# Sharing the one-hot construction of the table lookups between VectorE and ScalarE

A Trainium2 kernel in raw Bass, reviewed for correctness before it was run.

## The reference

~~~python
import numpy as np
import jax
import jax.numpy as jnp
def _softmax(x, axis=-1):
    return jax.nn.softmax(x, axis=axis)
def _gelu(x):
    return jax.nn.gelu(x, approximate=True)
def _silu(x):
    return jax.nn.silu(x)
def _sigmoid(x):
    return jax.nn.sigmoid(x)
def _layernorm(x, axis=-1, eps=1e-05):
    m = jnp.mean(x, axis=axis, keepdims=True)
    v = jnp.var(x, axis=axis, keepdims=True)
    return (x - m) / jnp.sqrt(v + eps)
def _scatter_add(tgt, idx, src, axis=0):
    return tgt.at[idx].add(src)
def _segment_sum(src, seg, n):
    return jax.ops.segment_sum(src, seg, n)
kernel_name = 'mk_dlrm_tower_d1_rec_r8_7f6306'
def setup_inputs(seed: int=0):
    np.random.seed(seed)
    _w = jnp.asarray
    def _rec_inputs():
        import jax
        import jax.numpy as jnp
        _tk = jax.random.key(seed)
        ids = jnp.stack([jax.random.randint(jax.random.fold_in(_tk, 200 + f), (512,), 0, v, jnp.int32) for f, v in enumerate([125000, 1000, 12500, 12500, 12500, 1250, 1000, 12500, 12500, 1250, 12500, 12500, 1250, 12500, 1000, 1250, 1250, 1250, 1000, 1000, 1000, 1000, 1000, 1250, 1250, 1250])], axis=1)
        tbl_0 = 0.05 * jax.random.normal(jax.random.fold_in(_tk, 500 + 0), (125000, 128), jnp.float32)
        tbl_1 = 0.05 * jax.random.normal(jax.random.fold_in(_tk, 500 + 1), (1000, 128), jnp.float32)
        tbl_2 = 0.05 * jax.random.normal(jax.random.fold_in(_tk, 500 + 2), (12500, 128), jnp.float32)
        tbl_3 = 0.05 * jax.random.normal(jax.random.fold_in(_tk, 500 + 3), (12500, 128), jnp.float32)
        tbl_4 = 0.05 * jax.random.normal(jax.random.fold_in(_tk, 500 + 4), (12500, 128), jnp.float32)
        tbl_5 = 0.05 * jax.random.normal(jax.random.fold_in(_tk, 500 + 5), (1250, 128), jnp.float32)
        tbl_6 = 0.05 * jax.random.normal(jax.random.fold_in(_tk, 500 + 6), (1000, 128), jnp.float32)
        tbl_7 = 0.05 * jax.random.normal(jax.random.fold_in(_tk, 500 + 7), (12500, 128), jnp.float32)
        tbl_8 = 0.05 * jax.random.normal(jax.random.fold_in(_tk, 500 + 8), (12500, 128), jnp.float32)
        tbl_9 = 0.05 * jax.random.normal(jax.random.fold_in(_tk, 500 + 9), (1250, 128), jnp.float32)
        tbl_10 = 0.05 * jax.random.normal(jax.random.fold_in(_tk, 500 + 10), (12500, 128), jnp.float32)
        tbl_11 = 0.05 * jax.random.normal(jax.random.fold_in(_tk, 500 + 11), (12500, 128), jnp.float32)
        tbl_12 = 0.05 * jax.random.normal(jax.random.fold_in(_tk, 500 + 12), (1250, 128), jnp.float32)
        tbl_13 = 0.05 * jax.random.normal(jax.random.fold_in(_tk, 500 + 13), (12500, 128), jnp.float32)
        tbl_14 = 0.05 * jax.random.normal(jax.random.fold_in(_tk, 500 + 14), (1000, 128), jnp.float32)
        tbl_15 = 0.05 * jax.random.normal(jax.random.fold_in(_tk, 500 + 15), (1250, 128), jnp.float32)
        tbl_16 = 0.05 * jax.random.normal(jax.random.fold_in(_tk, 500 + 16), (1250, 128), jnp.float32)
        tbl_17 = 0.05 * jax.random.normal(jax.random.fold_in(_tk, 500 + 17), (1250, 128), jnp.float32)
        tbl_18 = 0.05 * jax.random.normal(jax.random.fold_in(_tk, 500 + 18), (1000, 128), jnp.float32)
        tbl_19 = 0.05 * jax.random.normal(jax.random.fold_in(_tk, 500 + 19), (1000, 128), jnp.float32)
        tbl_20 = 0.05 * jax.random.normal(jax.random.fold_in(_tk, 500 + 20), (1000, 128), jnp.float32)
        tbl_21 = 0.05 * jax.random.normal(jax.random.fold_in(_tk, 500 + 21), (1000, 128), jnp.float32)
        tbl_22 = 0.05 * jax.random.normal(jax.random.fold_in(_tk, 500 + 22), (1000, 128), jnp.float32)
        tbl_23 = 0.05 * jax.random.normal(jax.random.fold_in(_tk, 500 + 23), (1250, 128), jnp.float32)
        tbl_24 = 0.05 * jax.random.normal(jax.random.fold_in(_tk, 500 + 24), (1250, 128), jnp.float32)
        tbl_25 = 0.05 * jax.random.normal(jax.random.fold_in(_tk, 500 + 25), (1250, 128), jnp.float32)
        _rk = jax.random.fold_in(_tk, 7)
        r_dense_features = -0.000520686 + 1.00062 * jax.random.normal(jax.random.fold_in(_rk, 101), (512, 128), jnp.float32)
        W_top1 = 0.0405887 * jax.random.normal(jax.random.fold_in(_tk, 801), (607, 512), jnp.float32)
        W_top2 = 0.0441942 * jax.random.normal(jax.random.fold_in(_tk, 802), (512, 256), jnp.float32)
        W_top3 = 0.0625 * jax.random.normal(jax.random.fold_in(_tk, 803), (256, 1), jnp.float32)
        b_top1 = jnp.zeros((512,), jnp.float32)
        b_top2 = jnp.zeros((256,), jnp.float32)
        return (r_dense_features, ids, tbl_0, tbl_1, tbl_2, tbl_3, tbl_4, tbl_5, tbl_6, tbl_7, tbl_8, tbl_9, tbl_10, tbl_11, tbl_12, tbl_13, tbl_14, tbl_15, tbl_16, tbl_17, tbl_18, tbl_19, tbl_20, tbl_21, tbl_22, tbl_23, tbl_24, tbl_25, W_top1, b_top1, W_top2, b_top2, W_top3)
    r_dense_features, ids, tbl_0, tbl_1, tbl_2, tbl_3, tbl_4, tbl_5, tbl_6, tbl_7, tbl_8, tbl_9, tbl_10, tbl_11, tbl_12, tbl_13, tbl_14, tbl_15, tbl_16, tbl_17, tbl_18, tbl_19, tbl_20, tbl_21, tbl_22, tbl_23, tbl_24, tbl_25, W_top1, b_top1, W_top2, b_top2, W_top3 = _rec_inputs()
    def _L0_rec_setup():
        import jax, jax.numpy as jnp
        import numpy as np
        F = 26
        N = F + 1
        _TRIU_I, _TRIU_J = np.triu_indices(N, k=1)
        key = jax.random.key(seed)
        k1, k2 = jax.random.split(key)
        B, D = (2048, 128)
        dense_features = jax.random.normal(k1, (B, D), dtype=jnp.float32)
        sparse_features = jax.random.normal(k2, (B, F, D), dtype=jnp.float32)
        return {'dense_features': dense_features, 'sparse_features': sparse_features}
    _L0_rec_all = _L0_rec_setup()
    _L0_rec_in = {k: v for k, v in _L0_rec_all.items() if k in ()}
    del _L0_rec_all
    return {'r_dense_features': r_dense_features, 'ids': ids, 'tbl_0': tbl_0, 'tbl_1': tbl_1, 'tbl_2': tbl_2, 'tbl_3': tbl_3, 'tbl_4': tbl_4, 'tbl_5': tbl_5, 'tbl_6': tbl_6, 'tbl_7': tbl_7, 'tbl_8': tbl_8, 'tbl_9': tbl_9, 'tbl_10': tbl_10, 'tbl_11': tbl_11, 'tbl_12': tbl_12, 'tbl_13': tbl_13, 'tbl_14': tbl_14, 'tbl_15': tbl_15, 'tbl_16': tbl_16, 'tbl_17': tbl_17, 'tbl_18': tbl_18, 'tbl_19': tbl_19, 'tbl_20': tbl_20, 'tbl_21': tbl_21, 'tbl_22': tbl_22, 'tbl_23': tbl_23, 'tbl_24': tbl_24, 'tbl_25': tbl_25, 'W_top1': W_top1, 'b_top1': b_top1, 'W_top2': W_top2, 'b_top2': b_top2, 'W_top3': W_top3}
def reference(r_dense_features, ids, tbl_0, tbl_1, tbl_2, tbl_3, tbl_4, tbl_5, tbl_6, tbl_7, tbl_8, tbl_9, tbl_10, tbl_11, tbl_12, tbl_13, tbl_14, tbl_15, tbl_16, tbl_17, tbl_18, tbl_19, tbl_20, tbl_21, tbl_22, tbl_23, tbl_24, tbl_25, W_top1, b_top1, W_top2, b_top2, W_top3):
    import jax
    import jax.numpy as jnp
    def _L0_rec_ref(dense_features, sparse_features):
        import jax, jax.numpy as jnp
        import numpy as np
        F = 26
        N = F + 1
        _TRIU_I, _TRIU_J = np.triu_indices(N, k=1)
        combined = jnp.concatenate([dense_features[:, None, :], sparse_features], axis=1)
        interactions = jnp.einsum('bnd,bmd->bnm', combined, combined)
        interactions_flat = interactions[:, _TRIU_I, _TRIU_J]
        return jnp.concatenate([dense_features, interactions_flat], axis=1)
    e = jnp.stack([tbl_0[ids[:, 0]], tbl_1[ids[:, 1]], tbl_2[ids[:, 2]], tbl_3[ids[:, 3]], tbl_4[ids[:, 4]], tbl_5[ids[:, 5]], tbl_6[ids[:, 6]], tbl_7[ids[:, 7]], tbl_8[ids[:, 8]], tbl_9[ids[:, 9]], tbl_10[ids[:, 10]], tbl_11[ids[:, 11]], tbl_12[ids[:, 12]], tbl_13[ids[:, 13]], tbl_14[ids[:, 14]], tbl_15[ids[:, 15]], tbl_16[ids[:, 16]], tbl_17[ids[:, 17]], tbl_18[ids[:, 18]], tbl_19[ids[:, 19]], tbl_20[ids[:, 20]], tbl_21[ids[:, 21]], tbl_22[ids[:, 22]], tbl_23[ids[:, 23]], tbl_24[ids[:, 24]], tbl_25[ids[:, 25]]], axis=1)
    z = _L0_rec_ref(r_dense_features, e)
    z = z.reshape(z.shape[0], -1)
    h = jnp.concatenate([z, r_dense_features], axis=1)
    h = jnp.maximum(h @ W_top1 + b_top1, 0.0)
    h = jnp.maximum(h @ W_top2 + b_top2, 0.0)
    y = h @ W_top3
    return y
_drawn_inputs = setup_inputs
def setup_inputs(seed=0):
    import zlib
    import numpy as np
    out = dict(_drawn_inputs(seed))
    spreads = {'b_top1': (0.0, 0.1), 'b_top2': (0.0, 0.1)}
    factors = {}
    for name, (base, spread) in spreads.items():
        noise = np.random.default_rng([zlib.crc32(name.encode()), seed]).standard_normal(out[name].shape)
        drawn = base * np.exp(spread * noise) if base else spread * noise
        out[name] = jnp.asarray(drawn.astype(out[name].dtype))
    for name, factor in factors.items():
        out[name] = (out[name] * factor).astype(out[name].dtype)
    return out
~~~

## The kernel before

This version passed the check below.

~~~python
from contextlib import ExitStack
import concourse.bass as bass
from concourse import mybir
F32 = mybir.dt.float32
I32 = mybir.dt.int32
U32 = mybir.dt.uint32
F32R = mybir.dt.float32r
ALU = mybir.AluOpType
ACT = mybir.ActivationFunctionType
P = 128
B = 512
D = 128
F = 26
N = F + 1
TILES = B // P
H1, H2 = 512, 256
QUAD = 32
QUADS = P // QUAD
BLOCKS = P // QUADS
CHUNKS = 6
REPEAT = 2
ROWS = N + REPEAT
TABLE_ROWS = [125000, 1000, 12500, 12500, 12500, 1250, 1000, 12500, 12500, 1250, 12500, 12500, 1250,
              12500, 1000, 1250, 1250, 1250, 1000, 1000, 1000, 1000, 1000, 1250, 1250, 1250]
LOOKED_UP = 8
by_size = sorted(range(F), key=lambda f: TABLE_ROWS[f])
LOOKUPS = by_size[:LOOKED_UP]
GATHERED = by_size[LOOKED_UP:]
SLOT_TABLE = [None] + GATHERED + LOOKUPS
TURNED = 1 + len(GATHERED)
FULL = [TABLE_ROWS[f] // P for f in LOOKUPS]
LAST = [TABLE_ROWS[f] % P for f in LOOKUPS]
MAX_BLOCKS = max(FULL) + 1
SIZES = sorted(set(FULL))
PER_GROUP = 4
GROUPS = [list(range(a, min(a + PER_GROUP, TURNED))) for a in range(0, TURNED, PER_GROUP)]
NG = len(GROUPS)
FIRST_UNITS = []
for _j in range(max(NG, LOOKED_UP)):
    FIRST_UNITS += [("turn", 0, _j)] * (_j < NG) + [("look", _j)] * (_j < LOOKED_UP)
UNITS = FIRST_UNITS + [("turn", t, g) for t in range(1, TILES) for g in range(NG)]
FIRST_SLOT = [6, 12, 18, 0]
LATE_SLOT = 24
def product_rows():
    where = {}
    for q in range(QUADS):
        for c in range(CHUNKS):
            late = q == QUADS - 1 and c < N - LATE_SLOT
            m = LATE_SLOT + c if late else FIRST_SLOT[q] + c
            for n in range(m):
                where[c, QUAD * q + n] = (n, m)
            if late:
                for n in range(c):
                    where[c, QUAD * q + N + n] = (n, c)
    assert sorted(where.values()) == [(n, m) for n in range(N) for m in range(n + 1, N)]
    return where
def dlrm_tower(nc, dense, ids, ids_t, tables, w1, w2, small, out):
    with ExitStack() as ctx:
        def sb(name, shape, dt=F32):
            return ctx.enter_context(nc.sbuf_tensor(name, shape, dt))
        def psum(name, shape):
            return ctx.enter_context(nc.psum_tensor(name, shape, F32))
        def sem(name):
            return ctx.enter_context(nc.semaphore(name))
        idx = sb("idx", [P, TILES, F], I32)
        dense_rows = sb("dense_rows", [P, TILES, D])
        vecs = sb("vecs", [P, 2, TURNED, D])
        vecs_t = sb("vecs_t", [P, TILES, P, ROWS])
        dense_t = sb("dense_t", [P, TILES, P])
        ident = sb("ident", [P, P])
        w1_sb = sb("w1_sb", [P, 2 + CHUNKS, H1])
        w_dense = sb("w_dense", [P, H1])
        w2_sb = sb("w2_sb", [P, H1 // P, H2])
        small_sb = sb("small_sb", [P, 8])
        b1_col, b2_col, w3_col = small_sb[:, 0:4], small_sb[:, 4:6], small_sb[:, 6:8]
        prods = sb("prods", [P, TILES, CHUNKS, P])
        h1 = sb("h1", [P, 2, H1 // P, P])
        h2 = sb("h2", [P, 2, H2 // P, P])
        y_sb = sb("y_sb", [1, B])
        ids_all = sb("ids_all", [P, LOOKED_UP, B], I32)
        row_of = sb("row_of", [P, len(SIZES), MAX_BLOCKS])
        table = sb("table", [P, 2, MAX_BLOCKS, D])
        table_hi = sb("table_hi", [P, 2, MAX_BLOCKS, D], F32R)
        table_lo = sb("table_lo", [P, 2, MAX_BLOCKS, D], F32R)
        one_hot = sb("one_hot", [P, 2, MAX_BLOCKS, B], F32R)
        turned = [psum(f"turned{i}", [P, PER_GROUP, P]) for i in range(2)]
        gram = [psum(f"gram{i}", [P, BLOCKS, QUAD]) for i in range(2)]
        h1_ps = psum("h1_ps", [P, H1 // P, P])
        h2_ps = psum("h2_ps", [P, H1 // P, P])
        idx_in = sem("idx_in")
        dense_in = sem("dense_in")
        w_in = sem("w_in")
        ids_all_in = [sem(f"ids_all_in{j}") for j in range(LOOKED_UP)]
        table_in = [sem(f"table_in{i}") for i in range(2)]
        table_zero = sem("table_zero")
        rows_ok = sem("rows_ok")
        hi_ok = sem("hi_ok")
        lo_ok = sem("lo_ok")
        hot_ok = sem("hot_ok")
        look_ok = sem("look_ok")
        look_out = sem("look_out")
        gathered = [[sem(f"gathered{t}_{g}") for g in range(len(GROUPS))] for t in range(TILES)]
        ident_zero = sem("ident_zero")
        ident_ok = sem("ident_ok")
        prods_zero = sem("prods_zero")
        w_dense_ok = sem("w_dense_ok")
        turned_ok = sem("turned_ok")
        slots_out = sem("slots_out")
        extra_out = sem("extra_out")
        gram_ok = sem("gram_ok")
        prods_dve = sem("prods_dve")
        prods_act = sem("prods_act")
        h1_ok = sem("h1_ok")
        h1_out = sem("h1_out")
        h2_ok = sem("h2_ok")
        h2_out = sem("h2_out")
        y_ok = sem("y_ok")
        y_out = sem("y_out")
        stored = sem("stored")
        BY_ENGINE = 2 * (QUADS + 1)
        def copy_products(engine, copy, done, t, quads):
            engine.wait_ge(gram_ok, t + 1)
            for i, q in enumerate(quads):
                src = gram[t % 2][QUAD * q:QUAD * (q + 1), :, :]
                for k in [3, 0, 1, 2]:
                    copy(prods[QUAD * k:QUAD * k + ROWS, t, :, q::QUADS],
                         src[0:ROWS, :, FIRST_SLOT[k]:FIRST_SLOT[k] + CHUNKS]
                         .rearrange("p b c -> p c b")).then_inc(done, 1)
                engine.wait_ge(done, BY_ENGINE * t + (QUADS + 1) * i + 1)
                copy(prods[QUAD * 3:QUAD * 3 + N, t, 0:N - LATE_SLOT, q::QUADS],
                     src[0:N, :, LATE_SLOT:N].rearrange("p b c -> p c b")).then_inc(done, 1)
        block = ctx.enter_context(nc.Block())
        @block.sync
        def _(sp):
            sp.dma_start(idx[:], ids.rearrange("(t p) f -> p t f", p=P)).then_inc(idx_in, 16)
            def load_table(j):
                f, full, last = LOOKUPS[j], FULL[j], LAST[j]
                if j == 0:
                    sp.wait_ge(table_zero, 1)
                if j >= 2:
                    sp.wait_ge(lo_ok, j - 1)
                sp.dma_start(table[:, j % 2, 0:full, :],
                             tables[f][0:full * P, :].rearrange("(p c) d -> p c d", p=P))\
                    .then_inc(table_in[j % 2], 16)
                sp.dma_start(table[0:last, j % 2, full, :], tables[f][full * P:full * P + last, :])\
                    .then_inc(table_in[j % 2], 16)
                sp.dma_start(ids_all[:, j, :], ids_t[f:f + 1, :].to_broadcast([P, B]))\
                    .then_inc(ids_all_in[j], 16)
            load_table(0)
            sp.dma_start(dense_rows[:], dense.rearrange("(t p) d -> p t d", p=P)).then_inc(dense_in, 16)
            for j in range(1, LOOKED_UP):
                load_table(j)
            sp.dma_start(w1_sb[:], w1).then_inc(w_in, 16)
            sp.dma_start(w2_sb[:], w2).then_inc(w_in, 16)
            sp.dma_start(small_sb[:], small).then_inc(w_in, 16)
            sp.wait_ge(y_out, TILES)
            sp.dma_start(out.rearrange("b o -> o b"), y_sb[:]).then_inc(stored, 16)
            sp.wait_ge(stored, 16)
        @block.gpsimd
        def _(pool):
            nc.gpsimd.memset(ident[:], 0.0).then_inc(ident_zero, 1)
            pool.wait_ge(ident_zero, 1)
            nc.gpsimd.affine_select(out=ident[:], in_=ident[:], compare_op=ALU.not_equal, fill=1.0, base=0,
                                    pattern=[[-1, P]], channel_multiplier=1).then_inc(ident_ok, 1)
            nc.gpsimd.memset(table[:], 0.0).then_inc(table_zero, 1)
            for i, full in enumerate(SIZES):
                nc.gpsimd.iota(row_of[:, i, 0:full], pattern=[[1, full]], base=0, channel_multiplier=full,
                               allow_small_or_imprecise_dtypes=True).then_inc(rows_ok, 1)
                nc.gpsimd.iota(row_of[:, i, full:full + 1], pattern=[[1, 1]], base=full * P,
                               channel_multiplier=1,
                               allow_small_or_imprecise_dtypes=True).then_inc(rows_ok, 1)
            pool.wait_ge(idx_in, 16)
            for t in range(TILES):
                for g, slots in enumerate(GROUPS):
                    if t >= 2:
                        pool.wait_ge(turned_ok, NG * (t - 2) + g + 1)
                    for s in slots:
                        if s:
                            f = SLOT_TABLE[s]
                            nc.gpsimd.indirect_dma_start(
                                out=vecs[:, t % 2, s, :], out_offset=None, in_=tables[f],
                                in_offset=bass.IndirectOffsetOnAxis(
                                    ap=idx[:, t, f:f + 1].bitcast(U32), axis=0),
                            ).then_inc(gathered[t][g], 16)
        @block.tensor
        def _(pe):
            def mlp1(t):
                pe.wait_ge(prods_dve, BY_ENGINE * (t + 1))
                pe.wait_ge(prods_act, BY_ENGINE * (t + 1))
                if t == 0:
                    pe.wait_ge(w_in, 48)
                    pe.wait_ge(w_dense_ok, 1)
                if t >= 1:
                    pe.wait_ge(h1_out, 4 * t)
                for o in range(H1 // P):
                    cols = slice(o * P, (o + 1) * P)
                    nc.tensor.matmul(h1_ps[:, o, :], w_dense[:, cols], dense_t[:, t, :], start=True, stop=False)
                    for c in range(CHUNKS):
                        mm = nc.tensor.matmul(h1_ps[:, o, :], w1_sb[:, 2 + c, cols], prods[:, t, c, :],
                                              start=False, stop=(c == CHUNKS - 1))
                mm.then_inc(h1_ok, 1)
            def mlp2(t):
                pe.wait_ge(h1_out, 4 * (t + 1))
                if t >= 1:
                    pe.wait_ge(y_out, t)
                for o in range(H2 // P):
                    for c in range(H1 // P):
                        mm = nc.tensor.matmul(h2_ps[:, o, :], w2_sb[:, c, o * P:(o + 1) * P], h1[:, t % 2, c, :],
                                              start=(c == 0), stop=(c == H1 // P - 1))
                mm.then_inc(h2_ok, 1)
            def mlp3(t):
                pe.wait_ge(h2_out, 2 * (t + 1))
                for c in range(H2 // P):
                    mm = nc.tensor.matmul(h2_ps[0:1, 3, :], w3_col[:, c:c + 1], h2[:, t % 2, c, :],
                                          start=(c == 0), stop=(c == H2 // P - 1))
                mm.then_inc(y_ok, 1)
            def bank_free(k):
                if k < 2:
                    return
                before = UNITS[:k - 1]
                if before[-1][0] == "look":
                    pe.wait_ge(look_out, sum(u[0] == "look" for u in before))
                else:
                    pe.wait_ge(slots_out, sum(u[0] == "turn" for u in before))
            def turn(k, t, g):
                slots = GROUPS[g]
                pe.wait_ge(gathered[t][g], 16 * sum(s > 0 for s in slots))
                bank_free(k)
                for j, s in enumerate(slots):
                    mm = nc.tensor.transpose(turned[k % 2][:, j, :],
                                             vecs[:, t % 2, s, :] if s else dense_rows[:, t, :], ident[:])
                mm.then_inc(turned_ok, 1)
            def look_up(k, j):
                bank_free(k)
                pe.wait_ge(lo_ok, j + 1)
                for c in range(FULL[j] + 1):
                    rows = P if c < FULL[j] else LAST[j]
                    pe.wait_ge(hot_ok, sum(FULL[:j]) + j + c + 1)
                    for part in (table_hi, table_lo):
                        mm = nc.tensor.matmul(turned[k % 2].rearrange("p s r -> p (s r)"),
                                              part[0:rows, j % 2, c, :], one_hot[0:rows, j % 2, c, :],
                                              start=(c == 0 and part is table_hi),
                                              stop=(c == FULL[j] and part is table_lo))
                mm.then_inc(look_ok, 1)
            def products(t):
                pe.wait_ge(slots_out, NG * (t + 1))
                pe.wait_ge(extra_out, 2 * (t + 1))
                if t == 0:
                    pe.wait_ge(look_out, LOOKED_UP)
                if t >= 2:
                    pe.wait_ge(prods_dve, BY_ENGINE * (t - 1))
                    pe.wait_ge(prods_act, BY_ENGINE * (t - 1))
                for blk in range(BLOCKS):
                    for q in range(QUADS):
                        x = vecs_t[:, t, QUADS * blk + q, :]
                        mm = nc.tensor.matmul(gram[t % 2][QUAD * q:QUAD * q + ROWS, blk, 0:N], x[:, 0:ROWS],
                                              x[:, 0:N], start=True, stop=True)
                mm.then_inc(gram_ok, 1)
            pe.wait_ge(ident_ok, 1)
            pe.wait_ge(dense_in, 16)
            k = 0
            for unit in FIRST_UNITS:
                if unit[0] == "turn":
                    turn(k, *unit[1:])
                else:
                    look_up(k, unit[1])
                k += 1
            for t in range(TILES):
                products(t)
                if t + 1 < TILES:
                    for g in range(NG):
                        turn(k, t + 1, g)
                        k += 1
                if t >= 1:
                    mlp1(t - 1)
                if t >= 2:
                    mlp2(t - 2)
                    mlp3(t - 2)
            mlp1(TILES - 1)
            for t in range(TILES - 2, TILES):
                mlp2(t)
                mlp3(t)
        @block.vector
        def _(dve):
            def copy_y(t):
                dve.wait_ge(y_ok, t + 1)
                nc.vector.tensor_copy(y_sb[:, t * P:(t + 1) * P], h2_ps[0:1, 3, :]).then_inc(y_out, 1)
            nc.vector.memset(prods[:], 0.0).then_inc(prods_zero, 1)
            def make_one_hot(j):
                if j == 0:
                    dve.wait_ge(rows_ok, 2 * len(SIZES))
                dve.wait_ge(ids_all_in[j], 16)
                if j >= 2:
                    dve.wait_ge(look_ok, j - 1)
                for c in range(FULL[j] + 1):
                    at = row_of[:, SIZES.index(FULL[j]), c:c + 1]
                    nc.vector.tensor_scalar(one_hot[:, j % 2, c, :], ids_all[:, j, :], at, None,
                                            ALU.is_equal).then_inc(hot_ok, 1)
            def split_table(j):
                dve.wait_ge(hi_ok, j + 1)
                nb = FULL[j] + 1
                nc.vector.tensor_tensor(table_lo[:, j % 2, 0:nb, :], table[:, j % 2, 0:nb, :],
                                        table_hi[:, j % 2, 0:nb, :].bitcast(F32), ALU.subtract).then_inc(lo_ok, 1)
            turns = 0
            hot = 0
            for k, unit in enumerate(UNITS):
                if unit[0] == "look":
                    continue
                _, t, g = unit
                if t == 0 and hot < LOOKED_UP:
                    split_table(hot)
                    make_one_hot(hot)
                    hot += 1
                dve.wait_ge(turned_ok, turns + 1)
                slots = GROUPS[g]
                nc.vector.tensor_copy(
                    vecs_t[:, t, :, slots[0]:slots[-1] + 1].rearrange("d r s -> d s r"),
                    turned[k % 2][:, 0:len(slots), :]).then_inc(slots_out, 1)
                turns += 1
                if g < NG - 1:
                    continue
                while hot < LOOKED_UP:
                    split_table(hot)
                    make_one_hot(hot)
                    hot += 1
                if t == 0:
                    dve.wait_ge(w_in, 48)
                    nc.vector.tensor_tensor(w_dense[:], w1_sb[:, 0, :], w1_sb[:, 1, :], ALU.add)\
                        .then_inc(w_dense_ok, 1)
                    dve.wait_ge(prods_zero, 1)
                if t >= 1:
                    copy_products(dve, nc.vector.tensor_copy, prods_dve, t - 1, [0, 1])
                if t >= 3:
                    copy_y(t - 3)
            copy_products(dve, nc.vector.tensor_copy, prods_dve, TILES - 1, [0, 1])
            for t in range(TILES - 3, TILES):
                copy_y(t)
        @block.scalar
        def _(act):
            def relu1(t):
                if t == 0:
                    act.wait_ge(w_in, 48)
                if t >= 2:
                    act.wait_ge(h2_ok, t - 1)
                for o in range(H1 // P):
                    act.wait_ge(h1_ok, t + 1)
                    nc.scalar.activation(h1[:, t % 2, o, :], h1_ps[:, o, :], ACT.Relu,
                                         bias=b1_col[:, o:o + 1]).then_inc(h1_out, 1)
            def relu2(t):
                if t >= 2:
                    act.wait_ge(y_ok, t - 1)
                for o in range(H2 // P):
                    act.wait_ge(h2_ok, t + 1)
                    nc.scalar.activation(h2[:, t % 2, o, :], h2_ps[:, o, :], ACT.Relu,
                                         bias=b2_col[:, o:o + 1]).then_inc(h2_out, 1)
            def table_hi_part(j):
                nb = FULL[j] + 1
                act.wait_ge(table_in[j % 2], 32 * (j // 2 + 1))
                if j >= 2:
                    act.wait_ge(look_ok, j - 1)
                nc.scalar.copy(table_hi[:, j % 2, 0:nb, :], table[:, j % 2, 0:nb, :]).then_inc(hi_ok, 1)
            def slots_of_lookup(j):
                k = UNITS.index(("look", j))
                act.wait_ge(look_ok, j + 1)
                nc.scalar.copy(vecs_t[:, :, :, TURNED + j], turned[k % 2][:]).then_inc(look_out, 1)
            def extra_copies(t):
                act.wait_ge(slots_out, NG * t + 1)
                nc.scalar.copy(dense_t[:, t, :], vecs_t[:, t, :, 0]).then_inc(extra_out, 1)
                nc.scalar.copy(vecs_t[:, t, :, N:ROWS], vecs_t[:, t, :, 0:REPEAT]).then_inc(extra_out, 1)
            for j in range(2):
                table_hi_part(j)
            extra_copies(0)
            for j in range(LOOKED_UP):
                slots_of_lookup(j)
                if j + 2 < LOOKED_UP:
                    table_hi_part(j + 2)
            for t in range(TILES):
                if t == 0:
                    act.wait_ge(prods_zero, 1)
                copy_products(act, nc.scalar.copy, prods_act, t, [2, 3])
                if t + 1 < TILES:
                    extra_copies(t + 1)
                if t >= 1:
                    relu1(t - 1)
                if t >= 2:
                    relu2(t - 2)
            relu1(TILES - 1)
            for t in range(TILES - 2, TILES):
                relu2(t)
def kernel(**inputs):
    import numpy as np
    import concourse.bacc as bacc
    from concourse.bass_utils import run_bass_kernel_spmd
    nc = bacc.Bacc("TRN2", target_bir_lowering=False, num_devices=1)
    arrays = {}
    def given(name, a):
        a = np.ascontiguousarray(a)
        arrays[name] = a
        return nc.dram_tensor(name, a.shape, mybir.dt.from_np(a.dtype), kind="ExternalInput").ap()
    w = np.asarray(inputs["W_top1"])
    w1 = np.zeros((P, 2 + CHUNKS, H1), w.dtype)
    w1[:, 0] = w[0:D]
    w1[:, 1] = w[w.shape[0] - D:]
    number = {}
    for n in range(N):
        for m in range(n + 1, N):
            number[n, m] = len(number)
    feature = [0] + [1 + f for f in SLOT_TABLE[1:]]
    for (c, p), pair in product_rows().items():
        w1[p, 2 + c] = w[D + number[tuple(sorted(feature[s] for s in pair))]]
    w2 = np.asarray(inputs["W_top2"]).reshape(H1 // P, P, H2).transpose(1, 0, 2)
    cols = [np.asarray(inputs[k]).reshape(-1, P).T for k in ("b_top1", "b_top2", "W_top3")]
    dense = given("dense", inputs["r_dense_features"])
    ids = given("ids", inputs["ids"])
    ids_t = given("ids_t", np.asarray(inputs["ids"]).T)
    tables = [given(f"tbl_{f}", inputs[f"tbl_{f}"]) for f in range(F)]
    w1 = given("w1", w1)
    w2 = given("w2", w2)
    small = given("small", np.concatenate(cols, axis=1))
    out = nc.dram_tensor("y", (B, 1), F32, kind="ExternalOutput").ap()
    dlrm_tower(nc, dense, ids, ids_t, tables, w1, w2, small, out)
    r = run_bass_kernel_spmd(nc, [arrays], core_ids=[0])
    return r.results[0]["y"]
~~~

## The change

The eight smallest tables are looked up by multiplying them with one-hot matrices, which VectorE used to build alone, one block of 128 rows at a time. The change hands the last `BY_SCALAR = 2` blocks of each lookup to ScalarE. ScalarE forms the squared distance between each id and the block's row number, then takes `Relu(1 - distance)`, which is 1 on a match and 0 elsewhere. TensorE waits on `hot_ok` for VectorE's blocks and on the new `hot_scalar` for ScalarE's.

~~~diff
--- before.py
+++ after.py
@@ -30,8 +30,9 @@
 TURNED = 1 + len(GATHERED)
 FULL = [TABLE_ROWS[f] // P for f in LOOKUPS]
 LAST = [TABLE_ROWS[f] % P for f in LOOKUPS]
 MAX_BLOCKS = max(FULL) + 1
+BY_SCALAR = 2
 SIZES = sorted(set(FULL))
 PER_GROUP = 4
 GROUPS = [list(range(a, min(a + PER_GROUP, TURNED))) for a in range(0, TURNED, PER_GROUP)]
 NG = len(GROUPS)
@@ -89,8 +90,13 @@
         h2_ps = psum("h2_ps", [P, H1 // P, P])
         idx_in = sem("idx_in")
         dense_in = sem("dense_in")
         w_in = sem("w_in")
+        distance = sb("distance", [P, BY_SCALAR, B])
+        one = sb("one", [P, 1])
+        one_ok = sem("one_ok")
+        distance_ok = sem("distance_ok")
+        hot_scalar = sem("hot_scalar")
         ids_all_in = [sem(f"ids_all_in{j}") for j in range(LOOKED_UP)]
         table_in = [sem(f"table_in{i}") for i in range(2)]
         table_zero = sem("table_zero")
         rows_ok = sem("rows_ok")
@@ -234,9 +240,13 @@
                 bank_free(k)
                 pe.wait_ge(lo_ok, j + 1)
                 for c in range(FULL[j] + 1):
                     rows = P if c < FULL[j] else LAST[j]
-                    pe.wait_ge(hot_ok, sum(FULL[:j]) + j + c + 1)
+                    by_vector = FULL[j] + 1 - BY_SCALAR
+                    if c < by_vector:
+                        pe.wait_ge(hot_ok, sum(n + 1 - BY_SCALAR for n in FULL[:j]) + c + 1)
+                    else:
+                        pe.wait_ge(hot_scalar, BY_SCALAR * j + c - by_vector + 1)
                     for part in (table_hi, table_lo):
                         mm = nc.tensor.matmul(turned[k % 2].rearrange("p s r -> p (s r)"),
                                               part[0:rows, j % 2, c, :], one_hot[0:rows, j % 2, c, :],
                                               start=(c == 0 and part is table_hi),
@@ -284,16 +294,17 @@
         def _(dve):
             def copy_y(t):
                 dve.wait_ge(y_ok, t + 1)
                 nc.vector.tensor_copy(y_sb[:, t * P:(t + 1) * P], h2_ps[0:1, 3, :]).then_inc(y_out, 1)
+            nc.vector.memset(one[:], 1.0).then_inc(one_ok, 1)
             nc.vector.memset(prods[:], 0.0).then_inc(prods_zero, 1)
             def make_one_hot(j):
                 if j == 0:
                     dve.wait_ge(rows_ok, 2 * len(SIZES))
                 dve.wait_ge(ids_all_in[j], 16)
                 if j >= 2:
                     dve.wait_ge(look_ok, j - 1)
-                for c in range(FULL[j] + 1):
+                for c in range(FULL[j] + 1 - BY_SCALAR):
                     at = row_of[:, SIZES.index(FULL[j]), c:c + 1]
                     nc.vector.tensor_scalar(one_hot[:, j % 2, c, :], ids_all[:, j, :], at, None,
                                             ALU.is_equal).then_inc(hot_ok, 1)
             def split_table(j):
@@ -358,8 +369,26 @@
                 act.wait_ge(table_in[j % 2], 32 * (j // 2 + 1))
                 if j >= 2:
                     act.wait_ge(look_ok, j - 1)
                 nc.scalar.copy(table_hi[:, j % 2, 0:nb, :], table[:, j % 2, 0:nb, :]).then_inc(hi_ok, 1)
+            def make_one_hot_blocks(j):
+                if j == 0:
+                    act.wait_ge(rows_ok, 2 * len(SIZES))
+                    act.wait_ge(one_ok, 1)
+                act.wait_ge(ids_all_in[j], 16)
+                blocks = range(FULL[j] + 1 - BY_SCALAR, FULL[j] + 1)
+                for i, c in enumerate(blocks):
+                    if j >= 1:
+                        act.wait_ge(hot_scalar, BY_SCALAR * (j - 1) + i + 1)
+                    at = row_of[:, SIZES.index(FULL[j]), c:c + 1]
+                    nc.scalar.activation(distance[:, i, :], ids_all[:, j, :], ACT.Square, bias=at,
+                                         scale=-1.0).then_inc(distance_ok, 1)
+                if j >= 2:
+                    act.wait_ge(look_ok, j - 1)
+                for i, c in enumerate(blocks):
+                    act.wait_ge(distance_ok, BY_SCALAR * j + i + 1)
+                    nc.scalar.activation(one_hot[:, j % 2, c, :], distance[:, i, :], ACT.Relu, bias=one[:],
+                                         scale=-1.0).then_inc(hot_scalar, 1)
             def slots_of_lookup(j):
                 k = UNITS.index(("look", j))
                 act.wait_ge(look_ok, j + 1)
                 nc.scalar.copy(vecs_t[:, :, :, TURNED + j], turned[k % 2][:]).then_inc(look_out, 1)
@@ -368,13 +397,15 @@
                 nc.scalar.copy(dense_t[:, t, :], vecs_t[:, t, :, 0]).then_inc(extra_out, 1)
                 nc.scalar.copy(vecs_t[:, t, :, N:ROWS], vecs_t[:, t, :, 0:REPEAT]).then_inc(extra_out, 1)
             for j in range(2):
                 table_hi_part(j)
+                make_one_hot_blocks(j)
             extra_copies(0)
             for j in range(LOOKED_UP):
                 slots_of_lookup(j)
                 if j + 2 < LOOKED_UP:
                     table_hi_part(j + 2)
+                    make_one_hot_blocks(j + 2)
             for t in range(TILES):
                 if t == 0:
                     act.wait_ge(prods_zero, 1)
                 copy_products(act, nc.scalar.copy, prods_act, t, [2, 3])
~~~

## The check

The check is the build for the chip, then a run in the instruction-level simulator with its race detector on. The run must end, and the outputs must be finite and agree with the reference within bounds. The ways it can end:

A. it passes
B. a data race: two accesses to the same memory (SBUF, PSUM or DRAM) that nothing orders, a PSUM bank conflict among them
C. a semaphore race: a wait that different increments can meet, or an increment or clear that is not ordered with a wait and can change what the wait sees
D. deadlock or hang: instructions wait on each other for ever, whether the build finds the cycle, the simulator stops, or the run times out
E. NaN or inf turns up in an output or on the way
F. wrong values: finite, but they differ from the reference by more than the check allows
G. a read of memory that was never written or still holds another tile's data, or an access out of bounds
H. the build refuses the kernel: no space, an operand or instruction that the hardware rules do not allow, or a check of the builder such as low-precision accumulation
I. the chip stops the program with an error

## The review, before the run

Sizes first. The eight smallest tables all have 1000 rows, so `FULL` is 7, `LAST` is 104, `MAX_BLOCKS` is 8 and `SIZES` is `[7]`. VectorE builds blocks 0 to 5. ScalarE builds block 6 (full) and block 7 (the 104-row tail). Every block that TensorE reads has exactly one writer.

**Counts of `hot_ok` and `hot_scalar`.** VectorE now increments `hot_ok` six times per lookup. TensorE waits for `sum(n + 1 - BY_SCALAR for n in FULL[:j]) + c + 1`, which is 6j + c + 1 with c at most 5. ScalarE increments `hot_scalar` twice per lookup, and TensorE waits for `BY_SCALAR * j + c - by_vector + 1`, which is 2j+1 and then 2j+2. Each semaphore is incremented by one engine in program order, so no other increment can meet a wait.

**`distance`, two slots.** The Square of lookup j, slot i, overwrites what the Relu of lookup j-1 read. `act.wait_ge(hot_scalar, BY_SCALAR * (j - 1) + i + 1)` waits for exactly that Relu. The Relu reads after `distance_ok` reaches 2j+i+1, so the same-engine read after write has its own wait.

**`one_hot`, two slots.** Lookup j reuses the slot of lookup j-2. Both writers wait for `look_ok >= j - 1`, which the last matmul of lookup j-2 raises. The two engines write disjoint `c` ranges of the slot.

**Other inputs.** `ids_all[:, j, :]` has its own region and semaphore for each j, and ScalarE waits for 16. `row_of` is complete at `rows_ok >= 2`. `one` is written by VectorE's first memset and guarded by `one_ok`. All are written only once, so the waits on `rows_ok` and `one_ok` at j = 0 suffice.

**Deadlock.** ScalarE now builds blocks 0 before `table_hi_part(1)`. It needs only Pool's iotas, VectorE's first memset and SP's first load, none of which waits for ScalarE.

`make_one_hot_blocks(j + 2)` runs after `slots_of_lookup(j)`, so `look_ok >= j + 1` is already met. Its ids come after `lo_ok >= j + 1`, which needs `hi_ok >= j + 1`, produced earlier. Lookup j+2 on TensorE finds its blocks because ScalarE builds them before `slots_of_lookup(j + 1)`.

In the tail, look4 (k = 9) needs `look_out >= 4`, and look5 needs `slots_out >= 5`. VectorE's copy for turn 4 follows its one-hot 4, which needs `look_ok >= 3`. The chain advances.

**Numerics.** Ids and rows are at most 1023, so the difference is an exact integer and its square is below 2^20. A match gives Relu(1) = 1. A miss has distance at least 1, so the result is 0, and an error of one ulp in Square would leave about 1e-7. Padding rows 1000 to 1023 never match, and the tail matmul reads only `0:rows`.

**Dtypes.** Writing F32R from ScalarE already happens in `table_hi_part`, and the biases are fp32 `[P, 1]` operands. The int32 input to `activation` is new in this kernel. VectorE already converts the same ids in `tensor_scalar`. The Trainium skill's page "ScalarE: Activation LUTs" gives ScalarE's compute as fp32 internally, though it does not list input dtypes.

**Space.** The previous tensors total 200,672 bytes per partition. `distance` adds 4,096 and `one` adds 4, giving about 204,772. The Trainium skill's page "SBUF — State Buffer" gives about 208 KiB usable. PSUM stays at eight banks with the same ordering. Three more semaphores leave the total below the 256 on the core, of which some are reserved.

**Activation tables.** Square joins Relu and Copy. Any load needed is inserted by the build, and it could cost time but not values.

The place that deserves the least trust is `nc.scalar.activation(distance[:, i, :], ids_all[:, j, :], ACT.Square, bias=at, scale=-1.0)`, because of its int32 operand. Nothing in the code or pages shows it being refused, and the arithmetic is right if it is converted like any other stream.

Chances: A 91%, B 2%, C 1%, D 1%, E 0.5%, F 1.5%, G 0.5%, H 2%, I 0.5%.

Forecast: A

## The result

The version passed the check.

## Which parts matter

Each of these was run through the same check:

- the change without its part at lines 238 to 288 (from `pe.wait_ge(hot_ok, sum(FULL[:j]) + j + c + 1)`) of the kernel before: deadlocked ("DeadlockException: Deadlock detected! / simulate(): machine quiescent with 22 timeline(s) still parked — deadlock: /   core 0 I-1371: parked on SemWait { wait: SyncWait { sync_type: semaphore, id: 118, ant_name: Some("hi_ok"), wait_mode: sem_ge_imm, wait_value: Some(2), wait_reg: None }, receive_overhead_ns: 7 }")

## Why

The version passed, so the new waits and counts held in the simulator. One run with two of the edits left out together deadlocked.

**Left-out run.** Lines 238 to 288 of the kernel before cover two edits: TensorE's new waits, and `nc.vector.memset(one[:], 1.0).then_inc(one_ok, 1)`, inserted just before line 288. VectorE's shorter loop lies below that range and stayed.

- On ScalarE the code order is `table_hi_part(0)`, `make_one_hot_blocks(0)`, `table_hi_part(1)`. The second holds `act.wait_ge(one_ok, 1)`, and without the memset nothing increments `one_ok`. The third, which would raise `hi_ok` to 2, is never reached.
- On VectorE, `split_table(0)`, `make_one_hot(0)` and the first turn's copy come first, then `split_table(1)`, whose `dve.wait_ge(hi_ok, j + 1)` asks for 2.
- So VectorE waits for ScalarE, and ScalarE waits for an increment that does not exist. The printed parked wait, `hi_ok` with `wait_value: Some(2)`, fits only `split_table(1)`.

The message names one of 22 parked timelines, and the two edits were removed together. The run does not show what either edit does alone.

**TensorE's counts.** All eight tables have 1000 rows, so each lookup has 8 blocks, 6 by VectorE and 2 by ScalarE. The old wait, 8j + c + 1, assumed 8 increments of `hot_ok` per lookup.

With 6, lookup 0's wait for 7 could be met by lookup 1's blocks. At lookup 3 the wait for c = 6 is 31. VectorE has made 5 × 6 = 30 before it waits for turn 4, which stands after lookup 3 on TensorE. By count the old waits alone would also hang (not run).

The new waits, 6j + c + 1 on `hot_ok` and 2j + 1, 2j + 2 on `hot_scalar`, each have a single engine behind them.

**`distance`.** It has one slot per block index and is reused by every lookup. The Square waits for the Relu that read the slot: `act.wait_ge(hot_scalar, BY_SCALAR * (j - 1) + i + 1)`. The Relu waits for its Square: `act.wait_ge(distance_ok, BY_SCALAR * j + i + 1)`. Dropping either would leave two accesses of one engine ordered only by its queue (not run).

**`one_hot`.** VectorE writes blocks 0 to 5 and ScalarE blocks 6 and 7. Slot reuse after two lookups is covered by `look_ok >= j - 1`. On ScalarE that wait is already met, since `slots_of_lookup(j - 2)` waited for the same value earlier in the stream.

**Numbers.** Ids and row numbers are at most 1023, so the squared distance stays below 2^20 and can be held exactly in fp32. If Square returns it exactly, Relu of one minus it is 1 on a match and 0 otherwise. Row numbers 1000 to 1023 match no id, and TensorE reads only `0:rows` of the tail.

**Space.** The tensors take 200,672 bytes per partition before the change and 204,772 after, and the build accepted that.

The evidence does not settle whether each new wait is needed, nor whether the split is faster.

## On a chip

The pass does not show that ScalarE on the chip takes the int32 `ids_all` operand of the Square as the simulator does; nothing shown settles that dtype. The 1 on a match also rests on Square giving exactly 0 for 0, and the 0 for a row next to the id on Square giving no less than 1 for 1. The Trainium skill's page "ScalarE: Activation LUTs" lists square with a table budget of 1 ULP, but shows no accuracy measurement of that function.

## The review in hindsight

The review forecast A, and the version passed. The deciding step was recounting both semaphores with real sizes: "VectorE now increments `hot_ok` six times per lookup", set against waits of 6j + c + 1 and 2j + 1, 2j + 2.

The second useful step was seeing that ScalarE "now builds blocks 0 before `table_hi_part(1)`" and listing what that needs, VectorE's first memset among it. The left-out run stopped just there: without that memset, ScalarE never reaches `table_hi_part(1)`, and VectorE parks on `hi_ok` at 2.

Its list names the direct needs. SP's first load in turn waits for `table_zero` from Pool, and the memset that raises it comes before any Pool instruction that depends on ScalarE, so the conclusion stands.

The int32 operand was rightly named as the place of least trust. It rested on the analogy with VectorE's `tensor_scalar` and on ScalarE's fp32 compute, and the pass settles it for the build and the simulator only.

## What to carry to other kernels

When work that one engine did is split between two, recount every wait on the old semaphore: a total that assumed all blocks may no longer be reached, or may be reached by a later trip's increments. Give the new engine's share its own semaphore, so that each wait has one source. For each new wait placed in the middle of an engine's stream, find its increment and check which later increments of that engine others depend on; in the left-out run a missing `one_ok` increment surfaced as a wait on `hi_ok` on another engine.
